# A change to a kernel

A Trainium2 kernel in raw Bass. Each change is traced through the code before it is run; then its result is given, and at the end why.

## The inputs

From the reference program:

~~~python
kernel_name = 'mk_conv_seq_d1_conv_nhwc192_r4_ff4c45'
~~~

The reference program's inputs, by name, type and shape:

~~~text
x: float32 [16, 56, 56, 48]
L0_conv_norm1_g: float32 [48]
L0_conv_norm1_b: float32 [48]
L0_conv_qkv_w: float32 [48, 144]
L0_conv_qkv_b: float32 [144]
L0_conv_rpb_table: float32 [169, 6]
L0_conv_proj_w: float32 [48, 48]
L0_conv_proj_b: float32 [48]
L0_conv_norm2_g: float32 [48]
L0_conv_norm2_b: float32 [48]
L0_conv_fc1_w: float32 [48, 192]
L0_conv_fc1_b: float32 [192]
L0_conv_fc2_w: float32 [192, 48]
L0_conv_fc2_b: float32 [48]
~~~

## The kernel

This version passes the check below. Parts that the changes do not touch are left out, as marked.

~~~python
import numpy as np
import concourse.bass as bass
from concourse import mybir
from contextlib import ExitStack
B, H, W, C = 16, 56, 56, 48
WS, SS, NH = 7, 3, 6
N = WS * WS
HD = C // NH
HID = 4 * C
NWX = W // WS
EPS = 1e-5
UW = 16
QW = 4
QUADS = UW // QW
UNITS = B * (H // WS) * NWX // UW
EDGE = UNITS - UNITS // (H // WS)
TOK = UW * N
CH = 7
PT = TOK // CH
HALF = TOK // 2
PAIRS = UW // 2
G, HP = 2, 3
GP = 64
AP_ = GP + N
FULL = 128
HEADS = HP * G
ROWS = 2 * HD * HEADS
MROW = ROWS
HL = 2 * C + 1
COLS = HP * N
QN = QW * N
CP = HD + 1
SX, SWT = 4096.0, 64.0
SQ = 16.0
SB = SQ * SQ
SM = 4096.0
SV = 64.0
SO = 256.0
LOGP = 8 * float(np.log(2.0))
WQ = 0
WK = FULL
WV = 2 * FULL
WF1 = WV + C
WF1B = WF1 + FULL
WP = WF1B + 2 * FULL
WCOLS = WP + C
HTOK = 4 * PT
GW = HTOK + FULL - PT
TLAG = 3
PLAG = 5
def exists(u):
    return not isinstance(u, int) or 0 <= u < UNITS
def done(u):
    return min(max(u + 1, 0), UNITS) if isinstance(u, int) else u + 1
def wait(engine, semaphore, value):
    if not (isinstance(value, int) and value <= 0):
        engine.wait_ge(semaphore, value)
def t_pair(t, slot):
    return (t - 1, slot - TLAG) if slot >= TLAG else (t - 2, slot - TLAG + PAIRS)
def v_pair(t, slot):
    return (t - 1, slot - PLAG) if slot >= PLAG else (t - 2, slot - PLAG + PAIRS)
def blocks_of(u, par):
    return 8 * (HP + G) * (u - par) + 16 * (HP + G)
def lin_at(t, k):
    if not isinstance(t, int):
        return 6 * t + 1 + k
    return (4 * done(t) + (min(k, 4) if exists(t + 1) else 0) + done(t - 4) + (1 if k > 4 and exists(t - 3) else 0)
            + done(t - 1) + (1 if k > 5 and exists(t) else 0))
def swin_block_kernel(nc, x, weights, gains, shifts, w2, b2, rpb, lorow_d, maskt, ident, out):
    f32, f16 = mybir.dt.float32, mybir.dt.float16
    ALU, ACT, AX = mybir.AluOpType, mybir.ActivationFunctionType, mybir.AxisListType
    ctx = ExitStack()
    with ctx:
        def sb(name, shape, dt, within=ctx):
            return within.enter_context(nc.sbuf_tensor(name, shape, dt))
        def sem(name):
            return ctx.enter_context(nc.semaphore(name))
        xres = sb("xres", [PT, UNITS, CH * C], f32)
        nmean = sb("nmean", [PT, CH], f32)
        xc = [sb(f"xc{i}", [PT, CH, C], f32) for i in range(2)]
        sq = sb("sq", [PT, CH, C], f32)
        ssum = sb("ssum", [PT, CH], f32)
        sqsum = sb("sqsum", [PT, CH], f32)
        var = sb("var", [PT, CH], f32)
        rstd = sb("rstd", [PT, CH], f32)
        mhalf = sb("mhalf", [PT, CH], f32)
        xn = sb("xn", [PT, CH, C], f32)
        xtok = sb("xtok", [PT, CH, FULL], f16)
        wh = sb("wh", [HL, WCOLS], f16)
        wl = sb("wl", [HL, WCOLS], f16)
        w2h = sb("w2h", [128, 3, C], f16)
        w2l = sb("w2l", [128, 3, C], f16)
        b2t = sb("b2t", [PT, C], f32)
        idt = sb("idt", [FULL, FULL], f16)
        banks = [ctx.enter_context(nc.psum_tensor(f"bank{i}", [128, 512], f32)) for i in range(7)]
        psT = ctx.enter_context(nc.psum_tensor("psT", [128, 1024], f16))
        lin, sc, st, po = banks[0], banks[1:3], banks[3:5], banks[5:7]
        s_x = [sem(f"x_loaded{i}") for i in range(2)]
        s_const = sem("constants_loaded")
        s_prep = sem("weights_prepared")
        s_prep_p = sem("shift_products")
        s_link = sem("preparation_chain")
# ... lines 103 to 118 left out
        s_sb = sem("score_operands_ready")
        s_tb = [sem(f"tscore_operands_ready{i}") for i in range(2)]
        s_vz = sem("v_blocks_cleared")
        s_s = sem("scores_full")
# ... lines 123 to 127 left out
        s_st = sem("tscores_full")
        s_exp = sem("probs_ready")
        s_pl = sem("probs_low_ready")
        s_pv = sem("pv_done")
        s_rsum = sem("rsum_ready")
        s_norm = sem("attention_normalized")
        s_ohi = sem("o_high_ready")
        s_olo = sem("o_low_ready")
        s_otp = sem("o_transposed")
        s_OT = sem("OT_ready")
        s_pads = sem("mlp_pads_ready")
        s_h = sem("hidden_full")
        s_g = sem("gelu_ready")
        s_gl = sem("gelu_low_ready")
        s_x1b = sem("x1_with_bias")
        s_y = sem("y_full")
        s_yo = sem("y_ready")
        s_store = [sem(f"stored{i}") for i in range(2)]
        NCONST = 16 * 9
        def x_of(u):
            return xres[:, bass.ds(u, 1), :].rearrange("p u (c n) -> p (u c) n", n=C)
        def ln_sum(dve, u):
            nc.vector.tensor_reduce(ssum[:, :], x_of(u), AX.X, ALU.add).then_inc(s_sum, 1)
        def ln_mean(dve, n):
            dve.wait_ge(s_sum, n)
            nc.vector.tensor_scalar(nmean[:, :], ssum[:, :], -1.0 / C, None, ALU.mult).then_inc(s_mean, 1)
        def ln_centre(pool, u, par, n):
            wait(pool, s_xn, n - 2)
            pool.wait_ge(s_mean, n)
            nc.gpsimd.tensor_tensor(xc[par][:, :, :], x_of(u), nmean[:, :].unsqueeze(2).to_broadcast([PT, CH, C]),
                                    ALU.add).then_inc(s_xc, 1)
        def ln_square(act, par, n):
            wait(act, s_sqsum, n - 1)
            act.wait_ge(s_xc, n)
            nc.scalar.activation(sq[:, :, :], xc[par][:, :, :], ACT.Square).then_inc(s_sq, 1)
        def ln_sum_squares(dve, n):
            dve.wait_ge(s_sq, n)
            wait(dve, s_var, n - 1)
            nc.vector.tensor_reduce(sqsum[:, :], sq[:, :, :], AX.X, ALU.add).then_inc(s_sqsum, 1)
        def ln_variance(dve, n):
            dve.wait_ge(s_sqsum, n)
            nc.vector.tensor_scalar(var[:, :], sqsum[:, :], 1.0 / C, EPS, ALU.mult, ALU.add).then_inc(s_var, 1)
        def ln_rsqrt(pool, n):
            wait(pool, s_xn, n - 1)
            pool.wait_ge(s_var, n)
            nc.gpsimd.tensor_tensor(rstd[:, :], var[:, :], mhalf[:, :], ALU.pow).then_inc(s_pow, 1)
        def ln_scale(pool, par, n):
            wait(pool, s_xlo, n - 1)
            pool.wait_ge(s_pow, n + 1)
            nc.gpsimd.tensor_tensor(xn[:, :, :], xc[par][:, :, :], rstd[:, :].unsqueeze(2).to_broadcast([PT, CH, C]),
                                    ALU.mult).then_inc(s_xn, 1)
        def ln_high(act, n):
            act.wait_ge(s_xn, n)
            wait(act, s_xtp, n - 1)
            nc.scalar.activation(xtok[:, :, 0:C], xn[:, :, :], ACT.Copy, scale=SX).then_inc(s_xhi, 1)
        def ln_low(dve, n):
            dve.wait_ge(s_xhi, n)
            nc.vector.scalar_tensor_tensor(xtok[:, :, C:2 * C], xn[:, :, :], SX, xtok[:, :, 0:C],
                                           ALU.mult, ALU.subtract).then_inc(s_xlo, 1)
        def x_transposes(pe, n):
            pe.wait_ge(s_xlo, n)
            for c in range(CH):
                i = nc.tensor.transpose(psT[:, c * PT:(c + 1) * PT], xtok[:, c, :], idt[0:PT, 0:PT])
            i.then_inc(s_xtp, 1)
        actx = ExitStack()
        ctx.enter_context(actx)
        def sba(name, shape, dt):
            return sb(name, shape, dt, actx)
        w32 = sba("w32", [HL, WCOLS], f32)
        gain = sba("gain", [2 * C, 2], f32)
        shift = sba("shift", [C, 2, HL], f32)
        w2f = sba("w2f", [128, 3, C], f32)
        rpb32 = sba("rpb32", [FULL, 2, COLS], f32)
        mask32 = sba("mask32", [FULL, 4, COLS], f32)
        bs_h = sba("bs_h", [AP_, 4, COLS], f16)
        bt_h = sba("bt_h", [AP_, 4, COLS], f16)
        bt_l = sba("bt_l", [AP_, 4, COLS], f16)
        lorow = sba("lorow", [FULL, 1], f32)
        xT = [sba(f"xT{i}", [HL, QUADS, GP, QW], f16) for i in range(2)]
        QAB = [sba(f"QAB{i}", [FULL, 2, QUADS, QN], f16) for i in range(2)]
        KA = [sba(f"KA{i}", [FULL, QUADS, QN], f16) for i in range(2)]
        KM = sba("KM", [FULL, QUADS, QN], f16)
        QAg = [sba(f"QAg{i}", [FULL, QUADS, G, GP, QW], f16) for i in range(2)]
        KAh = [sba(f"KAh{i}", [FULL, HP, QUADS, QN], f16) for i in range(2)]
        KAg = [sba(f"KAg{i}", [FULL, QUADS, G, GP, QW], f16) for i in range(2)]
        Qh = [sba(f"Qh{i}", [FULL, 2, HP, QUADS, QN], f16) for i in range(2)]
        Vh = [sba(f"Vh{i}", [AP_, 2, PAIRS, HP, G * CP], f16) for i in range(2)]
        Vl = [sba(f"Vl{i}", [AP_, 2, PAIRS, HP, G * CP], f16) for i in range(2)]
        rowmax = sba("rowmax", [AP_, QW, HP, QUADS], f32)
        m16 = sba("m16", [AP_, FULL], f16)
        mT = sba("mT", [HP * QUADS, G * QN], f16)
        p32 = [sba(f"p32_{i}", [AP_, 2, HP, N], f32) for i in range(4)]
        ph = [sba(f"ph{i}", [AP_, HP, 2, GP], f16) for i in range(4)]
        pl = [sba(f"pl{i}", [AP_, HP, 2, GP], f16) for i in range(4)]
        rsum = sba("rsum", [AP_, 2, 4 * HP * 2 * G], f32)
        on = sba("on", [AP_, PAIRS, C], f32)
        otok = sba("otok", [AP_, PAIRS, FULL], f16)
        OT = sba("OT", [HL, TOK + FULL - PT], f16)
        def v_src(w, g):
            return lin[w * GP:w * GP + N, 0:PAIRS * C].rearrange("p (a g d) -> p a g d", g=G, d=HD)[:, :, g, :]
        def v_dst(V, par, w, g):
            return V[par][g * GP:g * GP + N, w, :, :, g * CP:g * CP + HD].rearrange("p a h d -> p (a h) d")
        def attention_phase(e, step, prepare):
            step(-2, 0, False)
            if prepare:
                prepare()
            for t in range(-1, 3):
                step(t, t % 2, False)
            with e.Fori(3, EDGE - 2, 2) as i:
                step(i, 1, False)
                step(i + 1, 0, False)
            for t in range(EDGE - 1, EDGE + 2):
                step(t, t % 2, False)
            with e.Fori(EDGE + 2, UNITS - 3, 2) as i:
                step(i, 0, True)
                step(i + 1, 1, True)
            for t in range(UNITS - 2, UNITS + 3):
                step(t, t % 2, True)
        def wrapped(u, late):
            return u >= EDGE if isinstance(u, int) else late
        block = actx.enter_context(nc.Block())
        @block.sync
        def _(sp):
            def load(u, par):
                wait(sp, s_x[par], 8 * (u - par))
                sp.dma_start(xres[:, bass.ds(u, 1), :], x[bass.ds(u, 1), :, :].rearrange("u p n -> p u n")).then_inc(s_x[par], 16)
            for u in range(2):
                load(u, u % 2)
            for dst, src in ((w32, weights), (gain, gains), (shift, shifts), (idt, ident), (lorow, lorow_d), (rpb32, rpb),
                             (mask32, maskt), (w2f, w2), (b2t, b2)):
                sp.dma_start(dst[:], src).then_inc(s_const, 16)
            load(2, 0)
            def step(t, par, late):
                new = 1 - par
                if exists(t + 5) and not late:
                    load(t + 5, 1 - par)
                if isinstance(t, int) and t == EDGE + 1:
                    load(t + 6, par)
                if exists(t - 1):
                    sp.wait_ge(s_mT, done(t - 1))
                    for g in range(G):
                        sp.dma_start(Qh[new][MROW + g:MROW + g + 1, 1, :, :, :].rearrange("o a q n -> o (a q) n"),
                                     mT[:, g * QN:(g + 1) * QN]).then_inc(s_mrow, 16)
                if exists(t + 1):
                    sp.wait_ge(s_linfree, lin_at(t, 1) + 1)
                    for hp in range(HP):
                        sp.dma_start(KAh[new][hp:ROWS:HP, hp, :, :], KA[new][hp:ROWS:HP, :, :]).then_inc(s_sb, 16)
                    sp.wait_ge(s_high, 4 * done(t + 1))
                    for g in range(G):
                        sp.dma_start(QAg[new][g:ROWS:G, :, g, 0:N, :].rearrange("p q n w -> p q (n w)"),
                                     QAB[new][g:ROWS:G, 0, :, :]).then_inc(s_sb, 16)
                if exists(t):
                    wait(sp, s_st, PAIRS * done(t - 2))
                    if not exists(t + 1):
                        sp.wait_ge(s_linfree, lin_at(t - 1, 3) + 1)
                    for hp in range(HP):
                        sp.dma_start(Qh[par][hp:ROWS:HP, :, hp, :, :], QAB[par][hp:ROWS:HP, :, :, :]).then_inc(s_tb[par], 16)
                    for g in range(G):
                        sp.dma_start(KAg[par][g:MROW + G:G, :, g, 0:N, :].rearrange("p q n w -> p q (n w)"),
                                     KA[par][g:MROW + G:G, :, :]).then_inc(s_tb[par], 16)
            attention_phase(sp, step, None)
        @block.gpsimd
        def _(pool):
            nc.gpsimd.memset(mhalf[:, :], -0.5).then_inc(s_pow, 1)
            pool.wait_ge(s_pow, 1)
            def step(t, par, late):
                def low(u, p):
                    pool.wait_ge(s_exp, PAIRS * u + p + 1)
                    nc.gpsimd.tensor_tensor(pl[p % 4][:, :, :, 0:N].rearrange("p a w n -> p w a n"), p32[p % 4][:, :, :, :],
                                            ph[p % 4][:, :, :, 0:N].rearrange("p a w n -> p w a n"),
                                            ALU.subtract).then_inc(s_pl, 1)
                for s in range(PAIRS):
                    u, p = t_pair(t, s)
                    if exists(u):
                        low(u, p)
                    if exists(t + 2):
                        if s == 1:
                            ln_centre(pool, t + 2, par, t + 3)
                        if s == 3:
                            ln_rsqrt(pool, t + 3)
                        if s == 4:
                            ln_scale(pool, par, t + 3)
            def prepare():
                pool.wait_ge(s_prep, 1)
            attention_phase(pool, step, prepare)
        @block.scalar
        def _(act):
            def step(t, par, late):
                def qk_high(j):
                    new, piece = 1 - par, slice(2 * (j % 2), 2 * (j % 2) + 2)
                    src = lin[:, 0:HALF].rearrange("p (q n) -> p q n", n=QN)
                    act.wait_ge(s_lin, lin_at(t, j) + 1)
                    if j < 2:
                        wait(act, s_linfree, lin_at(t - 1, j) + 1 if exists(t) else 0)
                        nc.scalar.activation(KM[:, piece, :], src, ACT.Copy, scale=lorow[:, 0:1]).then_inc(s_high, 1)
                    else:
                        if j == 2:
                            if exists(t - 1):
                                act.wait_ge(s_tb[new], blocks_of(t - 1, new))
                            wait(act, s_sb, 16 * (HP + G) * done(t - 1))
                        nc.scalar.activation(QAB[new][:, 0, piece, :], src, ACT.Copy,
                                             scale=SQ / (SX * SWT)).then_inc(s_high, 1)
                def v_high():
                    act.wait_ge(s_lin, lin_at(t, 5) + 1)
                    wait(act, s_pv, PAIRS * done(t - 2))
                    for w in range(2):
                        for g in range(G):
                            i = nc.scalar.activation(v_dst(Vh, par, w, g), v_src(w, g), ACT.Copy, scale=SV / (SX * SWT))
                    i.then_inc(s_vhigh, 1)
                def exp(u, p):
                    act.wait_ge(s_st, PAIRS * u + p + 1)
                    wait(act, s_pv, PAIRS * u + p - 3)
                    src = st[p % 2][0:AP_, 0:2 * COLS].rearrange("p (w a n) -> p w a n", w=2, n=N)
                    nc.scalar.activation(ph[p % 4][:, :, :, 0:N].rearrange("p a w n -> p w a n"), src, ACT.Exp,
                                         scale=1.0 / SB)
                    nc.scalar.activation(p32[p % 4][:, :, :, :], src, ACT.Exp, scale=1.0 / SB).then_inc(s_exp, 1)
                for s in range(PAIRS):
                    if exists(t + 1) and 1 <= s < 5:
                        qk_high(s - 1)
                    if exists(t + 2) and s == 6:
                        ln_high(act, t + 3)
                    if exists(t) and s == 6:
                        v_high()
                    u, p = t_pair(t, s)
                    if exists(u):
                        exp(u, p)
                    if exists(t - 3) and s == 1:
                        act.wait_ge(s_otp, done(t - 3))
                        for k in range(2):
                            i = nc.scalar.activation(OT[:, k * HALF:(k + 1) * HALF].rearrange("p (j w n) -> p j w n", w=QW, n=N),
                                                     psT[0:HL, k * QW * FULL:(k + 1) * QW * FULL]
                                                     .rearrange("p (w j n) -> p j w n", w=QW, n=GP)[:, :, :, 0:N],
                                                     ACT.Copy)
                        i.then_inc(s_OT, 1)
                    if exists(t + 2) and s == 2:
                        ln_square(act, par, t + 3)
                    if exists(t - 2) and s == 6:
                        act.wait_ge(s_norm, 2 * done(t - 2))
                        nc.scalar.activation(otok[:, :, 0:C], on[:, :, :], ACT.Copy).then_inc(s_ohi, 1)
                    if exists(t + 2) and s == 7:
                        act.wait_ge(s_xtp, done(t + 2))
                        nc.scalar.activation(xT[par][:, :, 0:N, :].rearrange("p q n w -> p q w n"),
                                             psT[0:HL, 0:TOK].rearrange("p (q w n) -> p q w n", w=QW, n=N),
                                             ACT.Copy).then_inc(s_xT, 1)
            def prepare():
                act.wait_ge(s_prep, 1)
            attention_phase(act, step, prepare)
        @block.tensor
        def _(pe):
            pe.wait_ge(s_const, NCONST)
            nc.tensor.matmul(banks[0][0:HL, 0:WF1], shift[:, 0, :], w32[0:C, 0:WF1], start=True, stop=True).then_inc(s_prep_p, 1)
            nc.tensor.matmul(banks[1][0:HL, 0:WP - WF1], shift[:, 1, :], w32[0:C, WF1:WP], start=True, stop=True)\
              .then_inc(s_prep_p, 1)
            def step(t, par, late):
                def lin_free(k):
                    wait(pe, s_linfree, lin_at(t, k))
                def qk_piece(j):
                    col = (WK, WQ)[j // 2]
                    if j == 0:
                        pe.wait_ge(s_xT, done(t + 1))
                    lin_free(j)
                    tok = xT[1 - par][:, 2 * (j % 2):2 * (j % 2) + 2, 0:N, :].rearrange("p q n w -> p q (n w)")
                    nc.tensor.matmul(lin[:, 0:HALF], wh[:, col:col + FULL], tok, start=True, stop=False)
                    nc.tensor.matmul(lin[:, 0:HALF], wl[:, col:col + FULL], tok, start=False, stop=True).then_inc(s_lin, 1)
                def v_piece():
                    lin_free(5)
                    for p in range(PAIRS):
                        first = 2 * (p // QW)
                        tok = xT[par][:, first:first + 2, :, p % QW].rearrange("p q n -> p (q n)")
                        dst = lin[:, p * C:(p + 1) * C]
                        nc.tensor.matmul(dst, tok, wh[:, WV:WV + C], start=True, stop=False)
                        i = nc.tensor.matmul(dst, tok, wl[:, WV:WV + C], start=False, stop=True)
                    i.then_inc(s_lin, 1)
                def of_window(blocks, p, w):
                    return blocks[:, :, 2 * (p // QW) + w, :].rearrange("p a (n w) -> p a n w", w=QW)[:, :, :, p % QW]
                def bias_pair(bank, table, in_last_strip, p, start):
                    kind = 2 * in_last_strip
                    if p % 4 == 3:
                        src = table[:, kind:kind + 2, :]
                    else:
                        src = table[:, kind:kind + 1, :].to_broadcast([AP_, 2, COLS])
                    nc.tensor.matmul(bank[:, 0:2 * COLS].rearrange("p (w n) -> p w n", w=2), idt[0:AP_, :], src,
                                     start=start, stop=False, skip_group_check=True)
                def scores(u, upar, p):
                    bank = sc[p % 2]
                    if p == 0:
                        pe.wait_ge(s_sb, 16 * (HP + G) * done(u))
                    wait(pe, s_max, PAIRS * u + p - 1)
                    bias_pair(bank, bs_h, wrapped(u, late), p, True)
                    for w in range(2):
                        i = nc.tensor.matmul(bank[:, w * COLS:(w + 1) * COLS],
                                             QAg[upar][:, 2 * (p // QW) + w, :, :, p % QW].rearrange("p g n -> p (g n)"),
                                             of_window(KAh[upar], p, w), start=False, stop=True, skip_group_check=True)
                    i.then_inc(s_s, 1)
                def t_scores(u, upar, p):
                    bank = st[p % 2]
                    if p == 0:
                        pe.wait_ge(s_tb[upar], blocks_of(u, upar))
                        pe.wait_ge(s_mrow, 16 * G * done(u))
                    wait(pe, s_exp, PAIRS * u + p - 1)
                    bias_pair(bank, bt_h, wrapped(u, late), p, True)
                    bias_pair(bank, bt_l, wrapped(u, late), p, False)
# ... lines 430 to 435 left out
                def pv(u, upar, p):
                    pe.wait_ge(s_pl, PAIRS * u + p + 1)
                    if p == 0:
                        pe.wait_ge(s_linfree, lin_at(t, 0))
# ... lines 440 to 489 left out
            def prepare():
                pe.wait_ge(s_prep, 1)
            attention_phase(pe, step, prepare)
        @block.vector
        def _(dve):
            chain = [0]
            def link(i):
                chain[0] += 1
                i.then_inc(s_link, 1)
                dve.wait_ge(s_link, chain[0])
# ... lines 500 to 524 left out
            def step(t, par, late):
                new = 1 - par
                def k_low(j):
                    piece = slice(2 * j, 2 * j + 2)
                    dve.wait_ge(s_high, 4 * done(t) + j + 1)
                    if j == 0:
                        if exists(t - 1):
                            dve.wait_ge(s_tb[new], blocks_of(t - 1, new))
                        wait(dve, s_sb, 16 * (HP + G) * done(t - 1))
                    nc.vector.scalar_tensor_tensor(KA[new][:, piece, :], lin[:, 0:HALF].rearrange("p (q n) -> p q n", n=QN),
                                                   SQ / (SX * SWT), KM[:, piece, :], ALU.mult,
                                                   ALU.subtract).then_inc(s_linfree, 1)
                def q_low(j):
                    piece = slice(2 * j, 2 * j + 2)
                    dve.wait_ge(s_high, 4 * done(t) + j + 3)
                    nc.vector.scalar_tensor_tensor(QAB[new][:, 1, piece, :],
                                                   lin[:, 0:HALF].rearrange("p (q n) -> p q n", n=QN),
                                                   SQ / (SX * SWT), QAB[new][:, 0, piece, :],
                                                   ALU.mult, ALU.subtract).then_inc(s_linfree, 1)
                def v_low():
                    dve.wait_ge(s_vhigh, done(t))
                    for w in range(2):
                        for g in range(G):
                            i = nc.vector.scalar_tensor_tensor(v_dst(Vl, par, w, g), v_src(w, g), SV / (SX * SWT),
                                                               v_dst(Vh, par, w, g), ALU.mult, ALU.subtract)
                    i.then_inc(s_linfree, 1)
                def rmax(p):
                    dve.wait_ge(s_s, PAIRS * t + p + 1)
                    if p == 0:
                        wait(dve, s_m16, done(t - 1))
                    pair = slice(2 * (p // QW), 2 * (p // QW) + 2)
                    nc.vector.tensor_reduce(rowmax[:, p % QW, :, pair].rearrange("p a q -> p q a"),
                                            sc[p % 2][0:AP_, 0:2 * COLS].rearrange("p (q a n) -> p q a n", q=2, n=N),
                                            AX.X, ALU.max).then_inc(s_max, 1)
                def invert_sums(b):
                    dve.wait_ge(s_pv, PAIRS * (t - 2) + 4 * b + 4)
                    sums = po[b][0:AP_, 0:4 * HP * 2 * G * CP].rearrange("p (a d) -> p a d", d=CP)[:, :, HD]
                    nc.vector.reciprocal(rsum[:, b, :], sums).then_inc(s_rsum, 1)
                def normalize(b):
                    dve.wait_ge(s_rsum, 2 * (t - 2) + b + 1)
                    for w in range(2):
                        r = slice(w * GP, w * GP + N)
                        o = po[b][r, 0:4 * HP * 2 * G * CP].rearrange("p (a w g d) -> p a w g d", w=2, g=G, d=CP)[:, :, w, :, :]
                        dst = on[r, 4 * b:4 * b + 4, :].rearrange("p a (h g d) -> p (a h) g d", g=G, d=HD)
                        rs = rsum[r, b, :].rearrange("p (a w g) -> p a w g", w=2, g=G)[:, :, w, :]
                        i = nc.vector.tensor_tensor(dst, o[:, :, :, 0:HD], rs.unsqueeze(3).to_broadcast([N, 4 * HP, G, HD]),
                                                    ALU.mult)
                    i.then_inc(s_norm, 1)
                for s in range(PAIRS):
                    if exists(t + 2) and s == 0:
                        dve.wait_ge(s_x[par], 8 * (t + 2 - par) + 16)
# ... lines 576 to 591 left out
                    if exists(t - 1) and s == 0:
                        dve.wait_ge(s_mtp, done(t - 1))
                        wait(dve, s_mrow, 16 * G * done(t - 2))
                        nc.vector.tensor_copy(mT[:, :].rearrange("p (g n w) -> p w g n", n=N, w=QW),
                                              psT[0:HP * QUADS, 0:QW * FULL]
                                              .rearrange("p (w g n) -> p w g n", w=QW, n=GP)[:, :, :, 0:N]).then_inc(s_mT, 1)
                    if exists(t - 2) and s == 2:
                        normalize(0)
                    if exists(t - 3) and s == 5:
                        dve.wait_ge(s_lin, lin_at(t, 4) + 1)
                        y = lin[0:PT, 0:CH * C].rearrange("p (c n) -> p c n", n=C)
                        nc.vector.scalar_tensor_tensor(x_of(t - 3), y, 1.0 / (SO * SWT), x_of(t - 3),
                                                       ALU.mult, ALU.add).then_inc(s_linfree, 1)
                    if exists(t - 2) and s == 6:
                        normalize(1)
# ... lines 607 to 610 left out
                    if exists(t) and s == 7:
                        dve.wait_ge(s_max, PAIRS * done(t))
                        nc.vector.tensor_scalar(m16[:, 0:HP * UW], rowmax[:, :, :, :].rearrange("p w a q -> p (w a q)"),
                                                -1.0 / SM, LOGP * SB / SM,
                                                ALU.mult, ALU.add).then_inc(s_m16, 1)
                    if exists(t - 2) and s == 7:
                        dve.wait_ge(s_ohi, done(t - 2))
                        nc.vector.tensor_tensor(otok[:, :, C:2 * C], on[:, :, :], otok[:, :, 0:C],
                                                ALU.subtract).then_inc(s_olo, 1)
            def prepare():
                dve.wait_ge(s_const, NCONST)
                dve.wait_ge(s_prep_p, 2)
                row = w32[2 * C:HL, :]
                link(nc.vector.tensor_tensor(row[:, 0:WF1], row[:, 0:WF1], banks[0][2 * C:HL, 0:WF1], ALU.add))
                link(nc.vector.tensor_tensor(row[:, WF1:WP], row[:, WF1:WP], banks[1][2 * C:HL, 0:WP - WF1], ALU.add))
                link(nc.vector.tensor_scalar(w32[0:2 * C, 0:WF1], w32[0:2 * C, 0:WF1], gain[:, 0:1], None, ALU.mult))
                link(nc.vector.tensor_scalar(w32[0:2 * C, WF1:WP], w32[0:2 * C, WF1:WP], gain[:, 1:2], None, ALU.mult))
                link(nc.vector.tensor_scalar(w32[:, WQ:WQ + FULL], w32[:, WQ:WQ + FULL], float(HD ** -0.5), None, ALU.mult))
                link(nc.vector.tensor_scalar(wh[:, :], w32[:, :], SWT, None, ALU.mult))
                link(nc.vector.scalar_tensor_tensor(wl[:, :], w32[:, :], SWT, wh[:, :], ALU.mult, ALU.subtract))
                link(nc.vector.tensor_scalar(w2h[:, :, :], w2f[:, :, :], SWT, None, ALU.mult))
                f = "p a n -> p (a n)"
                link(nc.vector.scalar_tensor_tensor(w2l[:, :, :].rearrange(f), w2f[:, :, :].rearrange(f), SWT,
                                                    w2h[:, :, :].rearrange(f), ALU.mult, ALU.subtract))
                for k, (hi, lo) in enumerate(((bs_h, None), (bt_h, bt_l))):
                    for a in range(4):
                        both = p32[a][:, 0, :, :].rearrange(f)
                        link(nc.vector.tensor_tensor(both, mask32[0:AP_, a, :], rpb32[0:AP_, k, :], ALU.add))
                        link(nc.vector.tensor_scalar(hi[:, a, :], both, SB, None, ALU.mult))
                        if lo is not None:
                            link(nc.vector.scalar_tensor_tensor(lo[:, a, :], both, SB, hi[:, a, :], ALU.mult, ALU.subtract))
                nc.vector.memset(rowmax[:, :, :, :], 0.0).then_inc(s_prep, 1)
            attention_phase(dve, step, prepare)
        actx.close()
        hT = [sb(f"hT{i}", [HL, TOK], f16) for i in range(2)]
        gel = sb("gel", [128, 3, HTOK], f32)
        gh = [sb(f"gh{i}", [128, 3, GW], f16) for i in range(2)]
        gl = [sb(f"gl{i}", [128, 3, GW], f16) for i in range(2)]
        ybuf = [sb(f"ybuf{i}", [PT, CH * C], f32) for i in range(2)]
        def mlp_phase(e, step):
            for t in range(-5, 3):
                step(t, t % 2)
            with e.Fori(3, UNITS - 8, 2) as i:
                step(i, 1)
                step(i + 1, 0)
            for t in range(UNITS - 7, UNITS + 1):
                step(t, t % 2)
        block = ctx.enter_context(nc.Block())
        @block.sync
        def _(sp):
            def step(t, par):
                if exists(t - 1):
                    sp.wait_ge(s_yo, done(t - 1))
                    sp.dma_start(out[bass.ds(t - 1, 1), :, :].rearrange("u p n -> p (u n)"),
                                 ybuf[1 - par][:, :]).then_inc(s_store[1 - par], 16)
            mlp_phase(sp, step)
            for par in range(2):
                sp.wait_ge(s_store[par], 16 * UNITS // 2)
        @block.gpsimd
        def _(pool):
            def step(t, par):
                n = t + 5 + UNITS
                if exists(t + 4):
                    ln_centre(pool, t + 4, par, n)
                if exists(t + 3):
                    ln_rsqrt(pool, n - 1)
                    ln_scale(pool, 1 - par, n - 1)
                if exists(t + 4):
                    nc.gpsimd.tensor_tensor(x_of(t + 4), x_of(t + 4), b2t[:, :].unsqueeze(1).to_broadcast([PT, CH, C]),
                                            ALU.add).then_inc(s_x1b, 1)
            mlp_phase(pool, step)
        @block.scalar
        def _(act):
            def step(t, par):
                def gelu(k):
                    act.wait_ge(s_h, 3 * t + k + 1)
                    wait(act, s_gl, 3 * (t - 1) + k + 1)
                    hb = banks[3 * par + k]
                    cols = HTOK if k == 0 else 3 * PT
                    if k == 0:
                        wait(act, s_y, t - 1)
                    for dst in (gh[par], gel):
                        i = nc.scalar.activation(dst[:, k, 0:cols], hb[:, 0:cols], ACT.Gelu, scale=1.0 / (SX * SWT))
                        if k == 2:
                            i = nc.scalar.activation(dst[0:64, k, cols:HTOK], hb[0:64, cols:HTOK], ACT.Gelu,
                                                     scale=1.0 / (SX * SWT))
                    i.then_inc(s_g, 1)
                n = t + 5 + UNITS
                if isinstance(t, int) and t == 0:
                    act.wait_ge(s_pads, 1)
                if exists(t + 2):
                    ln_high(act, n - 2)
                if exists(t):
                    gelu(0)
                if exists(t + 1):
                    act.wait_ge(s_xtp, n - 3)
                    nc.scalar.activation(hT[1 - par][:, :], psT[0:HL, 0:TOK], ACT.Copy).then_inc(s_xT, 1)
                if exists(t):
                    gelu(1)
                if exists(t + 4):
                    ln_square(act, par, n)
                if exists(t):
                    gelu(2)
            mlp_phase(act, step)
        @block.tensor
        def _(pe):
            def step(t, par):
                if exists(t):
                    pe.wait_ge(s_xT, t + 1 + UNITS)
                    wait(pe, s_g, 3 * (t - 1))
                    for k in range(2):
                        lo, hi = (0, HTOK) if k == 0 else (HTOK, TOK)
                        dst = banks[3 * par + k][:, 0:hi - lo]
                        nc.tensor.matmul(dst, wh[:, WF1:WF1 + FULL], hT[par][:, lo:hi], start=True, stop=False)
                        nc.tensor.matmul(dst, wl[:, WF1:WF1 + FULL], hT[par][:, lo:hi], start=False, stop=True).then_inc(s_h, 1)
                    for k in range(2):
                        lo, hi = (0, HTOK) if k == 0 else (HTOK, TOK)
                        col = WF1B + k * FULL
                        for m, wt in enumerate((wh, wl)):
                            i = nc.tensor.matmul(banks[3 * par + 2][:, 0:hi - lo], wt[:, col:col + FULL], hT[par][:, lo:hi],
                                                 start=(k == 0 and m == 0), stop=(k == 1 and m == 1), skip_group_check=True)
                    i.then_inc(s_h, 1)
                if exists(t - 1):
                    pe.wait_ge(s_gl, 3 * t)
                    wait(pe, s_yo, t - 1)
                    for c in range(CH):
                        k, at = c // 4, (c % 4) * PT
                        dst = banks[6][:, c * C:(c + 1) * C]
                        terms = [(a[1 - par], r, wt, j) for r, j in ((k, 0), (2, 1 + k))
                                 for a, wt in ((gh, w2h), (gh, w2l), (gl, w2h))]
                        for m, (a, r, wt, j) in enumerate(terms):
                            i = nc.tensor.matmul(dst, a[:, r, at:at + FULL], wt[:, j, :], start=(m == 0), stop=(m == 5))
                    i.then_inc(s_y, 1)
                if exists(t + 2):
                    pe.wait_ge(s_xT, t + 2 + UNITS)
                    x_transposes(pe, t + 3 + UNITS)
            mlp_phase(pe, step)
        @block.vector
        def _(dve):
            nc.vector.memset(gel[64:128, 2, 3 * PT:HTOK], 0.0)
            for k in (*gh, *gl):
                i = nc.vector.memset(k[:, :, :], 0.0)
            i.then_inc(s_pads, 1)
            def step(t, par):
                def split(k):
                    dve.wait_ge(s_g, 3 * t + k + 1)
                    cols = 3 * PT if k == 1 else HTOK
                    nc.vector.tensor_tensor(gl[par][:, k, 0:cols], gel[:, k, 0:cols], gh[par][:, k, 0:cols],
                                            ALU.subtract).then_inc(s_gl, 1)
                n = t + 5 + UNITS
                if exists(t):
                    split(0)
                if exists(t + 2):
                    ln_low(dve, n - 2)
                if exists(t):
                    split(1)
                if exists(t + 5):
                    dve.wait_ge(s_xc, n)
                    ln_sum(dve, t + 5)
                    ln_mean(dve, n + 1)
                if exists(t):
                    split(2)
                if exists(t + 4):
                    ln_sum_squares(dve, n)
                    dve.wait_ge(s_pow, n)
                    ln_variance(dve, n)
                if exists(t - 1):
                    dve.wait_ge(s_y, done(t - 1))
                    dve.wait_ge(s_x1b, done(t - 1))
                    wait(dve, s_store[1 - par], 8 * (t - 1 - (1 - par)))
                    nc.vector.scalar_tensor_tensor(ybuf[1 - par][:, :].rearrange("p (c n) -> p c n", n=C),
                                                   banks[6][0:PT, 0:CH * C].rearrange("p (c n) -> p c n", n=C),
                                                   1.0 / SWT, x_of(t - 1), ALU.mult, ALU.add).then_inc(s_yo, 1)
            mlp_phase(dve, step)
def _windows(x):
    x = np.roll(x, (-SS, -SS), axis=(1, 2)).reshape(B, H // WS, WS, NWX, WS, C)
    x = x.transpose(1, 0, 3, 2, 4, 5).reshape(UNITS, CH, PT, C)
    return np.ascontiguousarray(x.transpose(0, 2, 1, 3)).reshape(UNITS, PT, CH * C)
def _image(y):
    y = y.reshape(UNITS, PT, CH, C).transpose(0, 2, 1, 3).reshape(H // WS, B, NWX, WS, WS, C)
    y = y.transpose(1, 0, 3, 2, 4, 5).reshape(B, H, W, C)
    return np.ascontiguousarray(np.roll(y, (SS, SS), axis=(1, 2)))
def _weights(qkv_w, qkv_b, proj_w, proj_b, fc1_w, fc1_b):
    def stack(w, b):
        return np.concatenate([w, w, b[None]], axis=0)
    qkv = stack(qkv_w, qkv_b)
    w = np.zeros((HL, WCOLS), np.float32)
    for k, at in enumerate((WQ, WK)):
        cols = qkv[:, k * C:(k + 1) * C].reshape(HL, HEADS, HD)[:, [2 * (j % HP) + j % G for j in range(HEADS)], :]
        cols = cols.transpose(0, 2, 1).reshape(HL, HD * HEADS)
        w[:, at:at + ROWS] = np.concatenate([cols, cols], axis=1)
    w[2 * C, WK + MROW:WK + MROW + G] = SM / SQ
    w[:, WV:WV + C] = qkv[:, 2 * C:3 * C]
    fc1 = stack(fc1_w, fc1_b)
    w[:, WF1:WF1 + 128] = fc1[:, 0:128]
    w[:, WF1B:WF1B + 64] = fc1[:, 128:HID]
    w[:, WF1B + FULL + 64:WF1B + 2 * FULL] = fc1[:, 128:HID]
    w[:, WP:WP + C] = stack(proj_w, proj_b)
    return w
def _position_bias(table):
    i = np.arange(N)
    r, c = i // WS, i % WS
    at = (r[:, None] - r[None, :] + WS - 1) * (2 * WS - 1) + (c[:, None] - c[None, :] + WS - 1)
    out = np.zeros((FULL, 2, HP, N), np.float32)
    for g in range(G):
        for hp in range(HP):
            m = table[:, 2 * hp + g][at]
            out[g * GP:g * GP + N, 0, hp] = m
            out[g * GP:g * GP + N, 1, hp] = m.T
    return out.reshape(FULL, 2, COLS)
def _window_mask():
    out = np.zeros((FULL, 4, HP, N), np.float32)
    i = np.arange(N)
    for kind in range(4):
        row = (i // WS >= WS - SS) if kind // 2 else np.zeros(N, bool)
        col = (i % WS >= WS - SS) if kind % 2 else np.zeros(N, bool)
        region = 2 * row + col
        m = np.where(region[:, None] != region[None, :], -100.0, 0.0)
        for g in range(G):
            out[g * GP:g * GP + N, kind] = m[:, None, :]
    return out.reshape(FULL, 4, COLS)
def kernel(**inputs):
    import concourse.bacc as bacc
    from concourse.bass_utils import run_bass_kernel_spmd
    p = {k.replace("L0_conv_", ""): np.asarray(v) for k, v in inputs.items()}
    shifts = np.zeros((C, 2, HL), np.float32)
    shifts[:, 0, 2 * C] = p["norm1_b"]
    shifts[:, 1, 2 * C] = p["norm2_b"]
    gains = np.stack([np.concatenate([p[k]] * 2) for k in ("norm1_g", "norm2_g")], axis=1)
    lorow = np.zeros((FULL, 1), np.float32)
    lorow[ROWS // 2:ROWS] = SQ / (SX * SWT)
    w2 = np.zeros((128, 3, C), np.float32)
    w2[:, 0] = p["fc2_w"][0:128]
    for k in range(2):
        w2[64 * k:64 * k + 64, 1 + k] = p["fc2_w"][128:HID]
    arrays = {
        "x": _windows(p["x"]),
        "weights": _weights(p["qkv_w"], p["qkv_b"], p["proj_w"], p["proj_b"], p["fc1_w"], p["fc1_b"]),
        "gains": gains,
        "shifts": shifts,
        "w2": w2,
        "b2": np.ascontiguousarray(np.broadcast_to(p["fc2_b"], (PT, C))),
        "rpb": _position_bias(p["rpb_table"]),
        "lorow": lorow,
        "maskt": _window_mask(),
        "ident": np.eye(128, dtype=np.float16),
    }
    nc = bacc.Bacc("TRN2", target_bir_lowering=False, num_devices=1)
    args = [nc.dram_tensor(f"in_{k}", a.shape, mybir.dt.from_np(a.dtype), kind="ExternalInput").ap()
            for k, a in arrays.items()]
    out = nc.dram_tensor("out_y", (UNITS, PT, CH * C), mybir.dt.float32, kind="ExternalOutput").ap()
    swin_block_kernel(nc, *args, out)
    r = run_bass_kernel_spmd(nc, [{f"in_{k}": a for k, a in arrays.items()}], core_ids=[0])
    return _image(r.results[0]["out_y"])
~~~

## The check

Each version is built for the chip and then run in the instruction-level simulator with its race detector on. The run must end, and the outputs must be finite and agree with the reference within bounds. A version can fail by a data race, a semaphore race, a deadlock, NaN or inf, wrong values, a read of memory that it has not written, or a refusal by the build. The simulator fills memory that was never written with NaN and refuses most reads of bytes that still belong to an earlier tile. The race detector takes semaphore waits and drains, with what follows from them, as order. Queue order serves between TensorE's matmuls and transposes, except in the row-tile case below; on another engine it does not order a compute instruction's write after an earlier compute instruction's read, whatever the distance. It also counts as data races, when nothing orders them, two engines on one PSUM bank and 32-partition quadrant, reads included; two matmuls from different row tiles of one tiling mode into one bank and quadrant; and two Pool instructions in which different Q7 cores both read or both write the same 16 partitions, the cores being counted from each operand's start partition. A wait on an engine's compute instruction covers its earlier compute instructions. Most reads of SBUF or PSUM bytes last written under another tensor's name are refused, padding included.

## Change 1, to the kernel above

~~~diff
--- before.py
+++ after.py
@@ -23,9 +23,13 @@
 GP = 64
 AP_ = GP + N
 FULL = 128
+KQ = 32
+KD = HP * HD
+MROW = KQ + KD
 HEADS = HP * G
-ROWS = 2 * HD * HEADS
-MROW = ROWS
+LOW = 66
+ROWS = LOW + HD * HEADS
+TROW = ROWS
 HL = 2 * C + 1
 COLS = HP * N
 QN = QW * N
@@ -66,7 +70,7 @@
         return 6 * t + 1 + k
     return (4 * done(t) + (min(k, 4) if exists(t + 1) else 0) + done(t - 4) + (1 if k > 4 and exists(t - 3) else 0)
             + done(t - 1) + (1 if k > 5 and exists(t) else 0))
-def swin_block_kernel(nc, x, weights, gains, shifts, w2, b2, rpb, lorow_d, maskt, ident, out):
+def swin_block_kernel(nc, x, weights, gains, shifts, w2, b2, rpb, headrow_d, grow_d, maskt, ident, onescol, out):
     f32, f16 = mybir.dt.float32, mybir.dt.float16
     ALU, ACT, AX = mybir.AluOpType, mybir.ActivationFunctionType, mybir.AxisListType
     ctx = ExitStack()
@@ -143,7 +147,7 @@
         s_y = sem("y_full")
         s_yo = sem("y_ready")
         s_store = [sem(f"stored{i}") for i in range(2)]
-        NCONST = 16 * 9
+        NCONST = 16 * 10
         def x_of(u):
             return xres[:, bass.ds(u, 1), :].rearrange("p u (c n) -> p (u c) n", n=C)
         def ln_sum(dve, u):
@@ -194,11 +198,12 @@
         def sba(name, shape, dt):
             return sb(name, shape, dt, actx)
         w32 = sba("w32", [HL, WCOLS], f32)
+        wqk = sba("wqk", [HL, 2, FULL], f32)
         gain = sba("gain", [2 * C, 2], f32)
         shift = sba("shift", [C, 2, HL], f32)
         w2f = sba("w2f", [128, 3, C], f32)
-        rpb32 = sba("rpb32", [FULL, 2, COLS], f32)
-        mask32 = sba("mask32", [FULL, 4, COLS], f32)
+        rpb32 = sba("rpb32", [AP_, 2, COLS], f32)
+        mask32 = sba("mask32", [AP_, 4, COLS], f32)
         bs_h = sba("bs_h", [AP_, 4, COLS], f16)
         bt_h = sba("bt_h", [AP_, 4, COLS], f16)
         bt_l = sba("bt_l", [AP_, 4, COLS], f16)
@@ -253,9 +258,10 @@
                 sp.dma_start(xres[:, bass.ds(u, 1), :], x[bass.ds(u, 1), :, :].rearrange("u p n -> p u n")).then_inc(s_x[par], 16)
             for u in range(2):
                 load(u, u % 2)
-            for dst, src in ((w32, weights), (gain, gains), (shift, shifts), (idt, ident), (lorow, lorow_d), (rpb32, rpb),
-                             (mask32, maskt), (w2f, w2), (b2t, b2)):
-                sp.dma_start(dst[:], src).then_inc(s_const, 16)
+            for dst, src in ((w32, weights), (gain, gains), (shift, shifts), (idt, ident),  (w2f, w2), (b2t, b2),
+                             (rpb32[0:PT], rpb[0:PT]), (rpb32[PT:AP_], rpb[PT:AP_]),
+                             (mask32[0:PT], maskt[0:PT]), (mask32[PT:AP_], maskt[PT:AP_])):
+                sp.dma_start(dst[:] if dst in (w32, gain, shift, idt, w2f, b2t) else dst, src).then_inc(s_const, 16)
             load(2, 0)
             def step(t, par, late):
                 new = 1 - par
@@ -266,7 +272,7 @@
                 if exists(t - 1):
                     sp.wait_ge(s_mT, done(t - 1))
                     for g in range(G):
-                        sp.dma_start(Qh[new][MROW + g:MROW + g + 1, 1, :, :, :].rearrange("o a q n -> o (a q) n"),
+                        sp.dma_start(Qh[new][TROW + g:TROW + g + 1, 1, :, :, :].rearrange("o a q n -> o (a q) n"),
                                      mT[:, g * QN:(g + 1) * QN]).then_inc(s_mrow, 16)
                 if exists(t + 1):
                     sp.wait_ge(s_linfree, lin_at(t, 1) + 1)
@@ -283,8 +289,8 @@
                     for hp in range(HP):
                         sp.dma_start(Qh[par][hp:ROWS:HP, :, hp, :, :], QAB[par][hp:ROWS:HP, :, :, :]).then_inc(s_tb[par], 16)
                     for g in range(G):
-                        sp.dma_start(KAg[par][g:MROW + G:G, :, g, 0:N, :].rearrange("p q n w -> p q (n w)"),
-                                     KA[par][g:MROW + G:G, :, :]).then_inc(s_tb[par], 16)
+                        sp.dma_start(KAg[par][g:TROW + G:G, :, g, 0:N, :].rearrange("p q n w -> p q (n w)"),
+                                     KA[par][g:TROW + G:G, :, :]).then_inc(s_tb[par], 16)
             attention_phase(sp, step, None)
         @block.gpsimd
         def _(pool):
@@ -626,16 +632,31 @@
                 link(nc.vector.tensor_scalar(w32[0:2 * C, 0:WF1], w32[0:2 * C, 0:WF1], gain[:, 0:1], None, ALU.mult))
                 link(nc.vector.tensor_scalar(w32[0:2 * C, WF1:WP], w32[0:2 * C, WF1:WP], gain[:, 1:2], None, ALU.mult))
                 link(nc.vector.tensor_scalar(w32[:, WQ:WQ + FULL], w32[:, WQ:WQ + FULL], float(HD ** -0.5), None, ALU.mult))
-                link(nc.vector.tensor_scalar(wh[:, :], w32[:, :], SWT, None, ALU.mult))
-                link(nc.vector.scalar_tensor_tensor(wl[:, :], w32[:, :], SWT, wh[:, :], ALU.mult, ALU.subtract))
+                link(nc.vector.memset(wqk[:, :, :], 0.0))
+                link(nc.vector.memset(wqk[2 * C:HL, 1, TROW:TROW + G], SM / SQ))
+                for j in range(HEADS):
+                    at = j % G * KQ + j % HP * HD
+                    for half in range(2):
+                        first = half * LOW + j
+                        i = nc.vector.tensor_copy(wqk[:, :, first:first + HEADS * (HD - 1) + 1:HEADS],
+                                                  w32[:, WQ:WV].rearrange("p (a n) -> p a n", a=2)[:, :, at:at + HD])
+                link(i)
+                link(nc.vector.tensor_scalar(wh[:, WQ:WV], wqk[:, :, :].rearrange("p a n -> p (a n)"), SWT, None, ALU.mult))
+                link(nc.vector.scalar_tensor_tensor(wl[:, WQ:WV], wqk[:, :, :].rearrange("p a n -> p (a n)"), SWT, wh[:, WQ:WV],
+                                                    ALU.mult, ALU.subtract))
+                link(nc.vector.tensor_scalar(wh[:, WV:WCOLS], w32[:, WV:WCOLS], SWT, None, ALU.mult))
+                link(nc.vector.scalar_tensor_tensor(wl[:, WV:WCOLS], w32[:, WV:WCOLS], SWT, wh[:, WV:WCOLS],
+                                                    ALU.mult, ALU.subtract))
                 link(nc.vector.tensor_scalar(w2h[:, :, :], w2f[:, :, :], SWT, None, ALU.mult))
+                link(nc.vector.tensor_reduce(lorow[:, :], idt[:, LOW:ROWS], AX.X, ALU.add))
+                link(nc.vector.tensor_scalar(lorow[:, :], lorow[:, :], SQ / (SX * SWT), None, ALU.mult))
                 f = "p a n -> p (a n)"
                 link(nc.vector.scalar_tensor_tensor(w2l[:, :, :].rearrange(f), w2f[:, :, :].rearrange(f), SWT,
                                                     w2h[:, :, :].rearrange(f), ALU.mult, ALU.subtract))
                 for k, (hi, lo) in enumerate(((bs_h, None), (bt_h, bt_l))):
                     for a in range(4):
                         both = p32[a][:, 0, :, :].rearrange(f)
-                        link(nc.vector.tensor_tensor(both, mask32[0:AP_, a, :], rpb32[0:AP_, k, :], ALU.add))
+                        link(nc.vector.tensor_tensor(both, mask32[:, a, :], rpb32[:, k, :], ALU.add))
                         link(nc.vector.tensor_scalar(hi[:, a, :], both, SB, None, ALU.mult))
                         if lo is not None:
                             link(nc.vector.scalar_tensor_tensor(lo[:, a, :], both, SB, hi[:, a, :], ALU.mult, ALU.subtract))
@@ -796,9 +817,10 @@
     qkv = stack(qkv_w, qkv_b)
     w = np.zeros((HL, WCOLS), np.float32)
     for k, at in enumerate((WQ, WK)):
-        cols = qkv[:, k * C:(k + 1) * C].reshape(HL, HEADS, HD)[:, [2 * (j % HP) + j % G for j in range(HEADS)], :]
-        cols = cols.transpose(0, 2, 1).reshape(HL, HD * HEADS)
-        w[:, at:at + ROWS] = np.concatenate([cols, cols], axis=1)
+        cols = qkv[:, k * C:(k + 1) * C].reshape(HL, HP, G, HD)
+        for quadrant in range(4):
+            c = at + quadrant * KQ
+            w[:, c:c + KD] = cols[:, :, quadrant % 2, :].reshape(HL, KD)
     w[2 * C, WK + MROW:WK + MROW + G] = SM / SQ
     w[:, WV:WV + C] = qkv[:, 2 * C:3 * C]
     fc1 = stack(fc1_w, fc1_b)
@@ -811,15 +833,15 @@
     i = np.arange(N)
     r, c = i // WS, i % WS
     at = (r[:, None] - r[None, :] + WS - 1) * (2 * WS - 1) + (c[:, None] - c[None, :] + WS - 1)
-    out = np.zeros((FULL, 2, HP, N), np.float32)
+    out = np.zeros((AP_, 2, HP, N), np.float32)
     for g in range(G):
         for hp in range(HP):
             m = table[:, 2 * hp + g][at]
             out[g * GP:g * GP + N, 0, hp] = m
             out[g * GP:g * GP + N, 1, hp] = m.T
-    return out.reshape(FULL, 2, COLS)
+    return out.reshape(AP_, 2, COLS)
 def _window_mask():
-    out = np.zeros((FULL, 4, HP, N), np.float32)
+    out = np.zeros((AP_, 4, HP, N), np.float32)
     i = np.arange(N)
     for kind in range(4):
         row = (i // WS >= WS - SS) if kind // 2 else np.zeros(N, bool)
@@ -828,7 +850,7 @@
         m = np.where(region[:, None] != region[None, :], -100.0, 0.0)
         for g in range(G):
             out[g * GP:g * GP + N, kind] = m[:, None, :]
-    return out.reshape(FULL, 4, COLS)
+    return out.reshape(AP_, 4, COLS)
 def kernel(**inputs):
     import concourse.bacc as bacc
     from concourse.bass_utils import run_bass_kernel_spmd
@@ -837,12 +859,21 @@
     shifts[:, 0, 2 * C] = p["norm1_b"]
     shifts[:, 1, 2 * C] = p["norm2_b"]
     gains = np.stack([np.concatenate([p[k]] * 2) for k in ("norm1_g", "norm2_g")], axis=1)
-    lorow = np.zeros((FULL, 1), np.float32)
-    lorow[ROWS // 2:ROWS] = SQ / (SX * SWT)
+    headrow = np.zeros((FULL, HP), np.float32)
+    grow = np.zeros((FULL, G), np.float32)
+    for quadrant in range(4):
+        for hp in range(HP):
+            headrow[quadrant * KQ + hp * HD:quadrant * KQ + (hp + 1) * HD, hp] = 1.0
+        grow[quadrant * KQ:quadrant * KQ + KD, quadrant % 2] = 1.0
+    for g in range(G):
+        grow[MROW + g, g] = 1.0
     w2 = np.zeros((128, 3, C), np.float32)
     w2[:, 0] = p["fc2_w"][0:128]
     for k in range(2):
         w2[64 * k:64 * k + 64, 1 + k] = p["fc2_w"][128:HID]
+    onescol = np.zeros((2, AP_, 2, PAIRS, HP, G, CP), np.float16)
+    for g in range(G):
+        onescol[0, g * GP:g * GP + N, :, :, :, g, HD] = SV / SO
     arrays = {
         "x": _windows(p["x"]),
         "weights": _weights(p["qkv_w"], p["qkv_b"], p["proj_w"], p["proj_b"], p["fc1_w"], p["fc1_b"]),
@@ -851,9 +882,11 @@
         "w2": w2,
         "b2": np.ascontiguousarray(np.broadcast_to(p["fc2_b"], (PT, C))),
         "rpb": _position_bias(p["rpb_table"]),
-        "lorow": lorow,
+        "headrow": headrow,
+        "grow": grow,
         "maskt": _window_mask(),
         "ident": np.eye(128, dtype=np.float16),
+        "onescol": onescol.reshape(2, AP_, 2, PAIRS, HP, G * CP),
     }
     nc = bacc.Bacc("TRN2", target_bir_lowering=False, num_devices=1)
     args = [nc.dram_tensor(f"in_{k}", a.shape, mybir.dt.from_np(a.dtype), kind="ExternalInput").ap()
~~~

### Trace

1. The hunks, in order.
 - Constants: `KQ=32`, `KD=24`, `MROW=56`, `LOW=66`, `ROWS=114`, `TROW=114` (before: `ROWS=MROW=96`).
 - Signature: `lorow_d` goes; `headrow_d`, `grow_d` and `onescol` arrive.
 - `NCONST` becomes 16*10.
 - New SBUF tensor `wqk [97,2,128] f32`; `rpb32` and `mask32` shrink from 128 to 113 partitions.
 - Sync queue: the constant loads are split and `lorow`'s load is removed; the `mT`, `KAg`, `KAh`, `QAg` and `Qh` copies use the new row counts.
 - Vector prepare: `wqk` is built, `wh`/`wl` are each written in two parts, and `lorow` is computed.
 - Host: weight layout, bias and mask heights, new arrays.

2. Arguments. The kernel takes `x, weights, gains, shifts, w2, b2, rpb, headrow_d, grow_d, maskt, ident, onescol, out`. The dictionary gives x, weights, gains, shifts, w2, b2, rpb, headrow, grow, maskt, ident, onescol, in that order. `headrow_d`, `grow_d` and `onescol` have no printed reader. `onescol` is built as (2,113,2,8,3,2,9) and reshaped to (2,113,2,8,3,18), which has equal size.

3. Does the constant count match? Six whole tensors (`w32, gain, shift, idt, w2f, b2t`) plus two halves each of `rpb32` and `mask32` make ten DMAs of 16, or 160. The vector and tensor queues wait for all 160, so no partial count is consumed. The halves are partitions 0:112 and 112:113, covering all 113. The conditional gives `dst[:]` for the six handles and the slice itself for the others. Prepare then reads `mask32[:, a, :]` and `rpb32[:, k, :]` with 113 partitions into `both`, also 113 high.

4. Do the weights land on the right heads? The host reshapes to (97,3,2,8), so index (hp, g) is head 2*hp+g. Quadrant g holds hp blocks of eight at column 32*g+8*hp.
 - For j=0, `at=0`, giving head 0.
 - For j=1, `at=32+8=40`, giving hp 1, g 1, head 3. The old order was `2*(j%HP)+j%G`=3 as well.
 - For j=5, `at=32+16=48`, giving head 5, where the old formula also gives 4+1=5.
 The destination is `first, first+6, ..., first+42`, the old d*6+j order. For half 1, j=5, the start is 71 and the end 114, inside 128. Source and destination are both [97,2,8]; the view with a=2 covers columns 0:256.

5. Is anything lost by copying after the folds? The norm shift is added to row 96 for columns 0:304, the gain is applied to rows 0:96, and the Q scale to columns 0:128, all on `w32` before the copies. Each is per-column or per-row, so permuting afterwards gives the same result. The host's 256 at `WK+56` is not copied, since copied columns end at 55. Instead `memset(wqk[96:97, 1, 114:116], SM/SQ)` supplies 256 to the K half. No fold touched that constant before either, because its columns in rows 0:96 are zero.

6. Order on the vector queue: the zero memset is linked, so it is complete before the row memset, also linked. Twelve copies follow with only the last linked. Their column sets are disjoint (0..47 and 66..113, one residue each), and 114..115 is apart from them. Could an early copy still be running when `wh[:, WQ:WV]` reads? The wait on the last copy covers the earlier ones under the check. The four `wh`/`wl` writes are linked singly and cover 0:256 and 256:736, all of `WCOLS`.

7. Who writes `lorow` now? `tensor_reduce(lorow, idt[:, 66:114], X, add)` sums 48 identity columns, giving 1 for partitions 66..113 and 0 elsewhere; the output is fp32 and linked. A linked multiply by `SQ/(SX*SWT)` follows. Vector has waited for `s_const`, so `idt` is loaded. The reader is `qk_high`, first active at t=-1; at t=-2, `exists(t+1)` is false. Act runs `prepare` with `s_prep >= 1` between the two, and that increment follows every linked instruction.

8. High and low rows. For rows 0..47 `KM` is 0, so `KA` is fp16 K. For rows 66..113 `KM` is fp16 K and `KA` becomes the residual. Rows 48..65 have zero weights, hence zeros in `QAB` and `KA`. For rows 114 and 115 `KM` is 0 and `KA` is 256*SQ=4096=SM, as at the old rows 96 and 97.

9. Do the strided copies still separate heads? 66 is divisible by 3 and by 2, so row 66+j+6d has residues j%3 and j%2, exactly as row j+6d. `hp:114:3` gives 38 partitions for each hp on both sides, and `g:114:2` gives 57. `g:116:2` gives 58 and ends with row 114+g, so each g receives its own shift row. The zero rows between add nothing. The DMA counts per step (3 for `KAh`, 2 for `QAg`, 3 for `Qh`, 2 for `KAg`) are unchanged, so `16*(HP+G)` and `blocks_of` hold. The Trainium skill's DMA page says an HWDGE transfer reaches the full 16 whatever number of engines it uses, so 38 or 57 partitions do not starve a wait.

10. The `mT` copy writes `Qh[new][114+g, 1]`. `Qh`'s own copies stop at row 113, so there is no overlap. What holds `Qh[114+g, 0]`, and rows outside the residues? Their clearing lies in lines 500 to 524, left out, as is the rest of `t_scores`; they are not guessed at. The printed `scores` reads all 128 partitions of `QAg` and `KAh`, and the earlier rows beyond 97 were in the same situation. One exposure is an unprinted use of `MROW`, which now means 56.

11. Space: does +1024 bytes per partition fit? The persistent tensors come to 97,320 bytes (`xres` 86,016). The attention tensors come to 96,628 including `wqk`. The total is 193,948 against about 208 KiB (212,992), well clear.

12. Operand legality: the row memset starts at partition 96; the other new vector instructions start at 0 in SBUF, with aligned fp32 or fp16. No new PSUM access appears, and no wait is removed except the `lorow` load's share of `s_const`, which the new count absorbs.

13. Weighing: no printed line yields a fault. The riskiest new access is the read of `wqk` after twelve copies with one link, closed by `link(i)`; next is `lorow` without its load, closed by the `s_prep` wait. The remaining doubt is the hidden clears and the hidden matmul range. The forecast is that the version passes.

Verdict before the run: it passes the check (chance of passing: 85 in 100).

### Result

The version passed the check.

## Why change 1 passed

A near version failed with a data race:

~~~text
RaceCondition: Single-core race (core 0)
WRITE(wqk) without proper synchronization with prior op WRITE(wqk) which is DVE instruction #44, but this WRITE is only synchronized with DVE instructions through #43.
Prior Instruction I-5084 : DVE Memset wait:S[preparation_chain]>=5 out=[dt.float32@wqk_set:[[256, 97], [1, 256]]] mode=Const constant=0 
Current Instruction I-5085 : DVE Memset out=[dt.float32@wqk_set+24818:[[256, 1], [1, 2]]] mode=Const constant=1132462080  update:S[preparation_chain]++1
~~~

From that version to this one:

~~~diff
--- before.py
+++ after.py
@@ -633,5 +633,5 @@
                 link(nc.vector.tensor_scalar(w32[0:2 * C, WF1:WP], w32[0:2 * C, WF1:WP], gain[:, 1:2], None, ALU.mult))
                 link(nc.vector.tensor_scalar(w32[:, WQ:WQ + FULL], w32[:, WQ:WQ + FULL], float(HD ** -0.5), None, ALU.mult))
-                nc.vector.memset(wqk[:, :, :], 0.0)
+                link(nc.vector.memset(wqk[:, :, :], 0.0))
                 link(nc.vector.memset(wqk[2 * C:HL, 1, TROW:TROW + G], SM / SQ))
                 for j in range(HEADS):
~~~

The easiest place to break is the building of `wqk`. It is zeroed whole, then `wqk[2 * C:HL, 1, TROW:TROW + G]` is set to `SM / SQ`, then twelve copies fill other columns. The 256 lies inside the zeroed area, so the two memsets must finish in that order.

`link` adds an increment of `s_link` and makes Vector wait for it. `link(nc.vector.memset(wqk[:, :, :], 0.0))` therefore ends before the row memset starts.

The near version drops only that `link`. Its message names the pair: I-5084 writes 97 partitions of 256 elements, and I-5085 writes two elements at offset 24818 = 96*256 + 128 + 114, with constant 1132462080, the bits of 256.0. I-5084 waits for 5, the five links before it, while I-5085 carries no wait.

The deciding rule, that queue order alone does not order two overlapping Vector writes, comes from the message. The Trainium skill's VectorE page warns of unsynchronised read-after-write on that engine and does not settle write-after-write. The near version on a chip: not run.

The twelve copies write disjoint columns, and `link(i)` on the last covers them before `wh` and `wl` read. `lorow`, no longer loaded, is computed in linked steps that finish before `s_prep`.

The trace in hindsight. Step 6 decided it: the zero memset is linked, so it is complete before the row memset, and the last copy's link covers the earlier copies. That first pair is the one the near version breaks; step 13 ranked the `wqk` read after the copies above it. 

Recounted: ten constant DMAs giving 160, 38, 57 and 58 partitions in the strided copies, and 97,320 + 96,628 = 193,948 bytes.

Step 10 left open the clearing of `Qh`, in left-out lines, and any unprinted use of `MROW`; the pass settles them for the simulator only.

To carry over. When a change fills a Vector scratch tensor with a whole-tensor memset and then overwrites part of it, check that a semaphore wait that covers the memset, or an explicit drain, stands between the two writes, since the checker did not take their queue order as order.
